# Transformer block: FP4-weight GELU feed-forward and causal sixteen-head attention

A Trainium2 kernel in raw Bass, and a series of changes to it. Each change is traced through the code, then its result is given.

The kernel keeps the activations `x` in SBUF and runs a feed-forward part, which unpacks FP4 weight pieces group by group, and an attention part over 16 heads. Matrix products with weights are split into high and low float32r halves. In attention each head has 40 score tiles in four blocks: the tensor queue writes scores into three PSUM banks, and the scalar queue's `exps` writes probabilities into `probs`, a ring of 12 slots. The tensor queue then accumulates values and sums into `out_bank`, `take_out` copies each finished block into `heads_out`, and for every head but the last the sync queue stores it to DRAM. Semaphore counts such as `probs_ready`, `out_ready`, `out_free` and `out_stored` order the queues, some of them seeded by a gpsimd `memset`.

## The inputs

The reference program's inputs, by name, type and shape:

~~~text
L0_attn_x: float32 [1, 2048, 512]
L0_attn_w_qkv: float32 [1536, 512]
L0_attn_b_qkv: float32 [1536]
L0_attn_w_out: float32 [512, 512]
L0_attn_b_out: float32 [512]
L0_ffn_gate_W_packed: int32 [4096, 256]
L0_ffn_gate_scales: float32 [4096, 16]
L0_ffn_up_W_packed: int32 [4096, 256]
L0_ffn_up_scales: float32 [4096, 16]
L0_ffn_down_W_packed: int32 [512, 2048]
L0_ffn_down_scales: float32 [512, 128]
~~~

## The kernel

This version passes the check below. Parts that the changes do not touch are left out, as marked.

~~~python
from contextlib import ExitStack
import concourse.bass as bass
from concourse import mybir
ALU = mybir.AluOpType
ACT = mybir.ActivationFunctionType
AX = mybir.AxisListType
F32 = mybir.dt.float32
F32R = mybir.dt.float32r
F16 = mybir.dt.float16
BF16 = mybir.dt.bfloat16
I32 = mybir.dt.int32
P = 128
TOKENS = 2048
D = 512
KT = D // P
TB = 512
NTB = TOKENS // TB
MLP = 4096
GROUP = 256
NGROUP = MLP // GROUP
PIECE = 512
NPIECE = 3
GATE, UP, DOWN = 0, 1, 2
FP4_BLOCK = 32
SCALE_ROWS = 8
HEADS = 16
HD = D // HEADS
TT = TOKENS // P
SM_SCALE = 1.0 / float(HD) ** 0.5
EPS = 1e-5
CODE = 2.0 ** 14
GELU_A = 0.044715
GELU_C = 0.7978845608028654
FFN_BACK = CODE * CODE * CODE * 0.25
MASKED = -1e30
def f32(ap):
    return ap.bitcast(F32)
def cols(i, n):
    return slice(i * n, (i + 1) * n)
def split_products(pe, out, w_high, w_low, x_high, x_low, first, last):
    pe.matmul(out, w_high, x_high, start=first, stop=False, skip_group_check=True)
    pe.matmul(out, w_high, x_low, start=False, stop=False, skip_group_check=True)
    return pe.matmul(out, w_low, x_high, start=False, stop=last, skip_group_check=True)
QUARTERS = TB // P
def quarter(j):
    return slice(j * HD, (j + 1) * HD)
class NormConstants:
    def __init__(self, nc, ctx):
        self.averager = ctx.enter_context(nc.sbuf_tensor("averager", [P, HD], F32))
        self.eps = ctx.enter_context(nc.sbuf_tensor("eps", [P, 1], F32))
        self.spreaders = ctx.enter_context(nc.sbuf_tensor("spreaders", [P, QUARTERS, P], F32))
        self.mean = ctx.enter_context(nc.sbuf_tensor("mean", [P, P], F32))
        self.std = ctx.enter_context(nc.sbuf_tensor("std", [P, P], F32))
        self.ready = ctx.enter_context(nc.semaphore("constants_ready"))
# ... lines 55 to 61 left out
    def wait(self, engine):
        engine.wait_ge(self.ready, 3 + QUARTERS)
class Norm:
    def __init__(self, nc, ctx, tag, x, x_high, x_low, centred, squares, constants, mean_bank, var_bank, x_loaded):
        def sem(name):
            return ctx.enter_context(nc.semaphore(f"{tag}_{name}"))
# ... lines 68 to 84 left out
        self.low_ready = sem("low_ready")
    def quarter_sums(self, pe, bank, tile, k):
        for j in range(QUARTERS):
            last = pe.matmul(bank[quarter(j), 0:P], self.averager[:], tile[:, cols(j, P)],
# ... lines 89 to 95 left out
    def sums(self, pe, tb):
# ... lines 97 to 100 left out
        for k in range(KT):
            last = self.quarter_sums(pe, self.mean_bank[tb % 2], self.x[:, k, cols(tb, TB)], k)
        last.then_inc(self.sums_ready, 1)
    def take_mean(self, act, tb):
        act.wait_ge(self.sums_ready, tb + 1)
        if tb >= 1:
            act.wait_ge(self.mean_ready, tb)
        act.activation(self.mean[:], self.mean_bank[tb % 2][:, 0:P], ACT.Copy).then_inc(self.mean_taken, 1)
    def spread_mean(self, pe, tb):
        pe.wait_ge(self.mean_taken, tb + 1)
# ... lines 111 to 125 left out
    def variance(self, pe, tb):
        if tb >= 2:
            pe.wait_ge(self.normed_ready, KT * (tb - 1))
        for k in range(KT):
            pe.wait_ge(self.squares_ready, KT * tb + k + 1)
            last = self.quarter_sums(pe, self.var_bank[tb % 2], self.squares[:, k, :], k)
        last.then_inc(self.variance_ready, 1)
    def standard_deviation(self, act, tb):
        act.wait_ge(self.variance_ready, tb + 1)
# ... lines 135 to 144 left out
    def scale(self, dve, tb):
        dve.wait_ge(self.spread_ready, tb + 1)
        for k in range(KT):
            tile = self.centred[tb % 2][:, k, :]
            dve.tensor_tensor(tile, tile, self.var_bank[tb % 2], ALU.mult).then_inc(self.normed_ready, 1)
    def high(self, act, tb):
        for k in range(KT):
            act.wait_ge(self.normed_ready, KT * tb + k + 1)
            act.activation(self.x_high[:, k, cols(tb, TB)], self.centred[tb % 2][:, k, :], ACT.Copy)\
               .then_inc(self.high_ready, 1)
# ... lines 155 to 159 left out
def ffn(nc, tag, x, bank, constants, packed, scales, x_in, x_out):
    with ExitStack() as ctx:
        def sb(name, shape, dtype):
            return ctx.enter_context(nc.sbuf_tensor(f"{tag}_{name}", shape, dtype))
        def sem(name):
            return ctx.enter_context(nc.semaphore(f"{tag}_{name}"))
# ... lines 166 to 171 left out
        with ExitStack() as overlaid:
            def norm_sb(name, shape):
                return overlaid.enter_context(nc.sbuf_tensor(f"{tag}_{name}", shape, F32))
# ... lines 175 to 209 left out
        def _(sp):
            def load_words(g, piece):
                sp.dma_start(words[:, piece, :], packed[g, piece]).then_inc(words_loaded[piece], 16)
                sp.dma_start(word_scales[:, piece, :],
                             scales[g, piece].unsqueeze(1).broadcast_to([SCALE_ROWS, P // SCALE_ROWS, PIECE]))\
                  .then_inc(words_loaded[piece], 16)
            if x_in is not None:
                sp.dma_start(x[:, :, cols(0, TB)], x_in[:, :, cols(0, TB)]).then_inc(x_loaded[0], 16)
            for piece in range(NPIECE):
                load_words(0, piece)
            if x_in is not None:
                for tb in range(1, NTB):
                    sp.dma_start(x[:, :, cols(tb, TB)], x_in[:, :, cols(tb, TB)]).then_inc(x_loaded[tb], 16)
            with sp.Fori(1, NGROUP) as g:
                for piece in range(NPIECE):
                    sp.wait_ge(weight_ready, NPIECE * g + (piece + 1 - NPIECE))
                    load_words(g, piece)
            if x_out is not None:
                for tb in range(NTB):
                    for k in range(KT):
                        st = NTB * (NGROUP - 1) + tb
                        sp.wait_ge(down_free, KT * st + KT + k + 1)
                        sp.dma_start(x_out[:, k, cols(tb, TB)], x[:, k, cols(tb, TB)]).then_inc(stored, 16)
                sp.wait_ge(stored, 16 * NTB * KT)
        @block.tensor
        def _(pe):
            def gate_up_part(gg, s, tb, m, piece, first=False, norm=False):
# ... lines 237 to 250 left out
                if piece == UP:
                    last.then_inc(gate_up_ready, 1)
            def gate_up_tile(gg, s, tb, m, norm=False):
                gate_up_part(gg, s, tb, m, GATE, norm=norm)
# ... lines 255 to 258 left out
            def down(gg, s, tb):
# ... lines 260 to 262 left out
                for k in range(KT):
                    pe.wait_ge(down_free, 32 * gg + (16 * s + 4 * tb + k + 1))
                    for m in range(2):
                        last = split_products(
                            pe, down_bank[k], w_high[s][:, m, DOWN, cols(k, P)],
                            w_low[s][:, m, DOWN, cols(k, P)],
                            inner[:, tb % 2, m, 0, :], inner[:, tb % 2, m, 1, :], m == 0, m == 1)
                    last.then_inc(down_ready, 1)
            def group(gg, s, last_group):
                for tb in range(NTB):
# ... lines 273 to 319 left out
        def _(dve):
            def unpack(gg, s, piece, first=False):
# ... lines 322 to 340 left out
                dve.tensor_tensor(weight[:, q % 2, :, :], halves,
                                  word_scales[:, piece, :].unsqueeze(1).broadcast_to([P, 2, PIECE]),
                                  ALU.mult).then_inc(weight_ready, 1)
            def gelu_tiles(gg, s, tb, tiles=range(2), first=False):
                for m in tiles:
                    i = 8 * s + 2 * tb + m
# ... lines 347 to 359 left out
            def add_down(gg, s, tb):
                for k in range(KT):
                    dve.wait_ge(down_ready, 32 * gg + (16 * s + 4 * tb + k + 1))
                    dve.scalar_tensor_tensor(out=x[:, k, cols(tb, TB)], in0=down_bank[k],
                                             scalar=FFN_BACK, in1=x[:, k, cols(tb, TB)],
                                             op0=ALU.mult, op1=ALU.add).then_inc(down_free, 1)
            def group(gg, s, last_group):
                for tb in range(NTB):
# ... lines 368 to 417 left out
        def _(act):
            def weight_high(gg, s, piece):
                q = 3 * s + piece
                act.wait_ge(weight_ready, 6 * gg + (q + 1))
                act.activation(w_high[s][:, :, piece, :], weight[:, q % 2, :, :], ACT.Copy)\
                   .then_inc(w_high_ready, 1)
            def gelu_tiles(gg, s, tb, tiles=range(2), after_down=None):
                for m in tiles:
                    i = 8 * s + 2 * tb + m
# ... lines 427 to 432 left out
                    if after_down is not None:
                        act.wait_ge(down_ready, KT * (after_down + 1))
                    act.activation(inner[:, tb % 2, m, 0, :], product[m], ACT.Copy).then_inc(inner_high_ready, 1)
            def group(gg, s, last_group):
                for tb in range(NTB):
# ... lines 438 to 482 left out
        def _(pool):
            def weight_low(gg, s, piece):
                q = 3 * s + piece
                pool.wait_ge(w_high_ready, 6 * gg + (q + 1))
                pool.tensor_tensor(w_low[s][:, :, piece, :], weight[:, q % 2, :, :],
                                   f32(w_high[s][:, :, piece, :]), ALU.subtract).then_inc(w_low_ready, 1)
            def gelu_tiles(gg, s, tb, tiles=range(2)):
                for m in tiles:
                    pool.wait_ge(inner_high_ready, 16 * gg + (8 * s + 2 * tb + m + 1))
                    pool.tensor_tensor(inner[:, tb % 2, m, 1, :], product[m],
                                       f32(inner[:, tb % 2, m, 0, :]), ALU.subtract)\
                        .then_inc(inner_low_ready, 1)
            def group(gg, s, last_group):
                for tb in range(NTB):
                    if tb < NTB - 1:
                        gelu_tiles(gg, s, tb + 1)
                    elif not last_group:
                        gelu_tiles(gg + s, 1 - s, 0)
                    if tb < NPIECE and not last_group:
                        weight_low(gg + s, 1 - s, tb)
            weight_low(0, 0, GATE)
            n.low(pool, 0)
            weight_low(0, 0, UP)
            n.low(pool, 1)
            gelu_tiles(0, 0, 0)
            gelu_tiles(0, 0, 1, [0])
            n.low(pool, 2)
            weight_low(0, 0, DOWN)
            gelu_tiles(0, 0, 1, [1])
            n.low(pool, 3)
            gelu_tiles(0, 0, 2)
            weight_low(0, 1, GATE)
            weight_low(0, 1, UP)
            gelu_tiles(0, 0, 3)
            weight_low(0, 1, DOWN)
            gelu_tiles(0, 1, 0)
            group(0, 1, False)
            with pool.Fori(1, NGROUP // 2 - 1) as gg:
                group(gg, 0, False)
                group(gg, 1, False)
            group(NGROUP // 2 - 1, 0, False)
            group(NGROUP // 2 - 1, 1, True)
BLOCKS = (3, 2, 1, 0)
TILES = [(b, kt) for b in BLOCKS for kt in range(4 * b + 4)]
RANK = {b: BLOCKS.index(b) for b in BLOCKS}
CHUNKS = [(b, qt, c) for b in BLOCKS for qt in range(4 * b, 4 * b + 4) for c in range(b + 1)]
SLOTS = len(TILES)
FIRST_OF_BLOCK = [[tile[0] for tile in TILES].index(b) for b in BLOCKS]
LAST_CHUNK = {b: max(m for m in range(SLOTS) if CHUNKS[m][0] == b) for b in BLOCKS}
OUT_DONE = [max(t for t in range(SLOTS) if TILES[t][0] == b) for b in BLOCKS]
NOUT = len(BLOCKS)
SCORE_BANKS = 3
BATCH = 4
AHEAD = BATCH
RING = 3 * BATCH
DIAGONAL_TILES = [t for t in range(SLOTS) if TILES[t][1] >= 4 * TILES[t][0]]
BATCHES = SLOTS // BATCH
ROWS_AT = {3: 0, 19: 3, 31: 2, 39: 1}
OWN_ROWS = (0,)
ITEMS = [item for t in range(SLOTS)
         for item in [("chunk", t)] + ([("rows", ROWS_AT[t])] if t in ROWS_AT else [])]
ITEMS_BEFORE = [item for item in ITEMS if item[0] == "chunk" or item[1] not in OWN_ROWS]
MAX_BANKS = 4
DIAGONAL = [m for m in range(SLOTS) if CHUNKS[m][2] == CHUNKS[m][0]]
def rows_of_values(q):
    return quarter(QUARTERS - 1 - q)
def rows_of_sums(q, last_head):
    return rows_of_values(q) if last_head else quarter(q)
def diagonal_rounds():
    for r in range(BATCH + 1):
        for lane in range(QUARTERS):
            q = QUARTERS - 1 - lane
            if r <= q:
                yield "values", q, r
            else:
                yield "sums", lane, r - q - 1
def place_of(s, item):
    during = s if item[0] == "rows" and item[1] in OWN_ROWS else s - 1
    if during < 0:
        return ITEMS_BEFORE.index(item)
    return len(ITEMS_BEFORE) + len(ITEMS) * during + ITEMS.index(item)
def item_at(place):
    if place < len(ITEMS_BEFORE):
        return ITEMS_BEFORE[place], 0
    during, i = divmod(place - len(ITEMS_BEFORE), len(ITEMS))
    return ITEMS[i], during + (ITEMS[i][0] == "chunk" or ITEMS[i][1] not in OWN_ROWS)
def max_bank_of(s, item):
    return place_of(s, item) % MAX_BANKS
class Heads:
    STACK = 3 * HD
    ROWS = STACK + 2
    LOAD = 7 * 16
    def __init__(self, nc, ctx, max_bank, qk_parts, v_parts):
        def sb(name, shape, dtype):
            return ctx.enter_context(nc.sbuf_tensor(name, shape, dtype))
        def sem(name):
            return ctx.enter_context(nc.semaphore(name))
        self.queries, self.keys, self.values = [], [], []
        with ExitStack() as overlaid:
            self.norm_centred = overlaid.enter_context(nc.sbuf_tensor("qkv_centred", [P, 2, KT, TB], F32))
# ... lines 583 to 596 left out
        with ExitStack() as overlaid:
            self.wv = overlaid.enter_context(nc.sbuf_tensor("wv", [P, KT, D], F32))
            self.wv_high = overlaid.enter_context(nc.sbuf_tensor("wv_high", [P, KT, D], F32R))
            self.wv_low = overlaid.enter_context(nc.sbuf_tensor("wv_low", [P, KT, D], F32R))
# ... lines 601 to 611 left out
    def add_slot(self, nc, ctx):
        i = len(self.queries)
        self.queries.append(ctx.enter_context(nc.sbuf_tensor(f"queries{i}", [self.ROWS, TOKENS], F32R)))
        self.keys.append(ctx.enter_context(nc.sbuf_tensor(f"keys{i}", [self.ROWS, TOKENS], F32R)))
        self.values.append(ctx.enter_context(nc.sbuf_tensor(f"values{i}", [P, TT, HD], F32)))
    def fill_ones(self, engine, i):
        engine.memset(f32(self.keys[i][self.STACK:self.ROWS, :]), 1.0).then_inc(self.constants_ready, 1)
        if i == 0:
            engine.memset(self.ones[:], 1.0).then_inc(self.constants_ready, 1)
    def load(self, sp, h, i):
        for part, row in ((0, 0), (1, HD), (0, 2 * HD)):
# ... lines 623 to 629 left out
    def wait_for_max_bank(self, pe, hp, s, item):
# ... lines 631 to 636 left out
        else:
            pe.wait_ge(self.rows_ready, 12 * hp + (NTB * s + RANK[j] + 1))
    def max_chunk(self, pe, hp, s, m):
        b, qt, c = CHUNKS[m]
# ... lines 641 to 646 left out
        last = pe.matmul(out[:, 0:width], self.queries[i][0:self.STACK, cols(qt, P)],
                         self.keys[i][0:self.STACK, c * TB:c * TB + width], start=True, stop=True,
                         skip_group_check=True)
        last.then_inc(self.max_scores_ready, 1)
    def rows(self, pe, hp, s, b, alone=False):
        pe.wait_ge(self.max_parts_ready, 12 * hp + (4 * s + RANK[b] + 1))
        if not alone:
            self.wait_for_max_bank(pe, hp, s, ("rows", b))
        for j in range(4):
            last = pe.matmul(self.max_bank[max_bank_of(s, ("rows", b))][0:2, cols(j, P)],
                             self.max_parts[:, b % 2, j, :], self.ident_r[:],
                             start=True, stop=True, skip_group_check=True)
        last.then_inc(self.rows_in_bank, 1)
    def take_max(self, dve, hp, s, m):
        b, qt, c = CHUNKS[m]
# ... lines 662 to 689 left out
    def store_rows(self, act, hp, s, b):
        act.wait_ge(self.rows_in_bank, 12 * hp + (4 * s + RANK[b] + 1))
        act.activation(self.queries[s % 3][self.STACK:self.ROWS, cols(b, TB)],
                       self.max_bank[max_bank_of(s, ("rows", b))][0:2, :], ACT.Copy).then_inc(self.rows_ready, 1)
FIRST_MAXIMA = 2 * NTB + 7
LEFT_TO_LAST = 3
# ... lines 696 to 702 left out
def project_in(nc, x, bank, constants, w_v, b_v, w_qk, b_qk, qk_parts, v_parts, heads):
    with ExitStack() as ctx:
        def sb(name, shape, dtype):
            return ctx.enter_context(nc.sbuf_tensor(name, shape, dtype))
        def sem(name):
            return ctx.enter_context(nc.semaphore(name))
        ITEM_BANKS = 4
        NTILES = 2 * KT
# ... lines 711 to 739 left out
        def _(sp):
            sp.dma_start(wv[:], w_v).then_inc(wv_loaded, 16)
            sp.dma_start(v_bias[:], b_v.partition_broadcast(P)).then_inc(bias_loaded, 16)
            sp.dma_start(qk_bias[:], b_qk).then_inc(bias_loaded, 16)
            sp.dma_start(wt[:], w_qk.rearrange("e p k o -> p e k o")).then_inc(wt_loaded, 16)
            for tt in range(TT):
                sp.wait_ge(full_ready, tt + 1)
                sp.dma_start(v_parts[:, :, tt, :].rearrange("h p c -> p h c"),
                             f32(parts[:, tt % ITEM_BANKS, 0, :]).rearrange("p (h c) -> p h c", c=HD))\
                  .then_inc(stored[tt % ITEM_BANKS], 16)
            def store_tile(ep, s, tb):
                sp.wait_ge(part_low_ready, 8 * ep + (4 * s + tb + 1))
                sp.dma_start(
                    qk_parts[:, bass.ds(P * ep + s * D, P), cols(tb, TB)].rearrange("l e t -> e l t"),
                    f32(parts[:, tb])).then_inc(stored[tb], 16)
            for s in range(2):
                for tb in range(NTB):
                    store_tile(0, s, tb)
            for i in range(ITEM_BANKS):
                sp.wait_ge(stored[i], 16 * (TT + 2 * NTB) // ITEM_BANKS)
            heads.load(sp, 0, 0)
            for s in range(2):
                for tb in range(NTB):
                    store_tile(1, s, tb)
            heads.load(sp, 1, 1)
            with sp.Fori(2, NTILES // 2) as ep:
                for s in range(2):
                    for tb in range(NTB):
                        store_tile(ep, s, tb)
            for s in range(ITEM_BANKS):
                sp.wait_ge(stored[s], 16 * (TT + NTILES * NTB) // ITEM_BANKS)
        @block.tensor
        def _(pe):
            def value_items(tts):
                for tt in tts:
# ... lines 775 to 777 left out
                    for k in range(KT):
# ... lines 779 to 784 left out
                        last = pe.matmul(bank[tt % ITEM_BANKS], x_high[:, k, cols(tt, P)], wv_low[:, k, :],
                                         start=False, stop=(k == KT - 1))
                    last.then_inc(item_ready, 1)
            n.sums(pe, 0)
            n.spread_mean(pe, 0)
# ... lines 790 to 811 left out
            for ep in range(NTILES // 2):
                for s in range(2):
                    pe.wait_ge(wt_low_ready, 2 * ep + (s + 1))
                    for tb in range(NTB):
                        pe.wait_ge(full_ready, 8 * ep + (TT + 4 * s + tb - ITEM_BANKS + 1))
                        for k in range(KT):
                            last = split_products(pe, bank[tb], wt_high[s][:, k, :], wt_low[s][:, k, :],
                                                  x_high[:, k, cols(tb, TB)], x_low[:, k, cols(tb, TB)],
                                                  k == 0, k == KT - 1)
                        last.then_inc(item_ready, 1)
                        for kind, j in head_items_after(ep, s, tb):
                            if kind == "chunk":
# ... lines 824 to 880 left out
        def _(act):
            def tile_high(ep, s):
                act.wait_ge(item_ready, 8 * ep + (TT + 4 * (s - 1)))
                act.activation(wt_high[s][:], wt[:, bass.ds(2 * ep + s, 1), :, :].rearrange("p o k c -> p (o k) c"),
                               ACT.Copy).then_inc(wt_high_ready, 1)
            def pair(ep, last_pair):
                for s in range(2):
                    if not (last_pair and s == 1):
                        tile_high(ep + s, 1 - s)
                    for tb in range(NTB):
                        i = TT + 4 * s + tb
                        act.wait_ge(full_ready, 8 * ep + (i + 1))
                        act.wait_ge(stored[tb], 32 * ep + 16 * (i // ITEM_BANKS))
                        act.activation(parts[:, tb, 0, :], full[:, tb % 2, :], ACT.Copy)\
                           .then_inc(part_high_ready, 1)
                        for kind, j in head_items_after(ep, s, tb):
                            if kind == "rows":
                                heads.store_rows(act, 0, 0, j)
            n.take_mean(act, 0)
            n.take_mean(act, 1)
            act.wait_ge(wv_loaded, 16)
            act.activation(wv_high[:], wv[:], ACT.Copy).then_inc(wv_high_ready, 1)
            n.square(act, 0)
            n.standard_deviation(act, 0)
            n.take_mean(act, 2)
            n.square(act, 1)
            n.take_mean(act, 3)
            n.high(act, 0)
            n.standard_deviation(act, 1)
            n.square(act, 2)
            n.high(act, 1)
            n.standard_deviation(act, 2)
            n.square(act, 3)
            n.high(act, 2)
            act.wait_ge(wt_loaded, 16)
            act.activation(wt_high[0][:], wt[:, 0, :, :], ACT.Copy).then_inc(wt_high_ready, 1)
            n.standard_deviation(act, 3)
            n.high(act, 3)
            for ep in range(NTILES // 2):
                pair(ep, ep == NTILES // 2 - 1)
        @block.gpsimd
        def _(pool):
            def tile_low(ep, s):
                pool.wait_ge(wt_high_ready, 2 * ep + (s + 1))
                pool.tensor_tensor(wt_low[s][:],
                                   wt[:, bass.ds(2 * ep + s, 1), :, :].rearrange("p o k c -> p (o k) c"),
                                   f32(wt_high[s][:]), ALU.subtract)\
                    .then_inc(wt_low_ready, 1)
            def pair(ep, last_pair):
                for s in range(2):
                    if not (last_pair and s == 1):
                        tile_low(ep + s, 1 - s)
                    for tb in range(NTB):
                        pool.wait_ge(part_high_ready, 8 * ep + (4 * s + tb + 1))
                        pool.tensor_tensor(parts[:, tb, 1, :], full[:, tb % 2, :],
                                           f32(parts[:, tb, 0, :]), ALU.subtract).then_inc(part_low_ready, 1)
            pool.wait_ge(wv_high_ready, 1)
            pool.tensor_tensor(wv_low[:], wv[:], f32(wv_high[:]), ALU.subtract).then_inc(wv_low_ready, 1)
            n.low(pool, 0)
            n.low(pool, 1)
            n.low(pool, 2)
            n.low(pool, 3)
            tile_low(0, 0)
            pool.memset(heads.ident[:], 0.0).then_inc(heads.filled, 1)
            pool.memset(heads.key_mask[:], 0.0).then_inc(heads.filled, 1)
            pool.memset(heads.query_mask[:], 0.0).then_inc(heads.filled, 1)
            pool.wait_ge(heads.filled, 3)
            pool.affine_select(out=heads.ident[:], in_=heads.ident[:], compare_op=ALU.not_equal, fill=1.0, base=0,
                               pattern=[[-1, P]], channel_multiplier=1).then_inc(heads.filled, 1)
            pool.affine_select(out=heads.key_mask[:], in_=heads.key_mask[:], compare_op=ALU.is_ge, fill=MASKED, base=0,
                               pattern=[[1, P]], channel_multiplier=-1).then_inc(heads.filled, 1)
            pool.affine_select(out=heads.query_mask[:, TB - P:TB], in_=heads.query_mask[:, TB - P:TB],
                               compare_op=ALU.is_ge, fill=MASKED, base=0, pattern=[[-1, P]],
                               channel_multiplier=1).then_inc(heads.filled, 1)
            with pool.Fori(0, NTILES // 2 - 1) as ep:
                pair(ep, False)
            pair(NTILES // 2 - 1, True)
HPT = P // HD
EARLY_HEADS = range(0, HEADS - HPT)
LATE_HEADS = range(HEADS - HPT, HEADS - 1)
LAST = HEADS - 1
LATE_K = KT - 1
STEPS = [(b, k) for b in (3, 2, 1) for k in range(LATE_K)] + [(3, LATE_K), (2, LATE_K)]
STEPS += [(0, k) for k in range(LATE_K)] + [(1, LATE_K), (0, LATE_K)]
STEPS_AT = {1: [0], 2: [1], 3: [2], 4: [3], 5: [4], 6: [5], 7: [6, 7], 8: [8, 9], 9: [10]}
BEHIND = range(11, len(STEPS))
UNITS = 8
LAST_OF_GROUP = [2, 5, 8, 9, 10, 13, 14, 15]
LAST_HEAD_OUT = (3, 2, 1, 0)
SCALED = [0, 1, 2, 3, 4, 5, 6, 7, 8, 9, "block 3", 10, 11, 12, "block 2", 13, 14, 15, "block 1", "block 0"]
# ... lines 971 to 975 left out
class OutProjection:
    def __init__(self, nc, ctx):
        def sb(name, shape, dtype):
            return ctx.enter_context(nc.sbuf_tensor(name, shape, dtype))
        def sem(name):
            return ctx.enter_context(nc.semaphore(name))
        self.wo_high = sb("wo_high", [P, KT, D], F32R)
        with ExitStack() as overlaid:
            self.wo = overlaid.enter_context(nc.sbuf_tensor("wo", [P, KT, D], F32))
# ... lines 985 to 987 left out
        with ExitStack() as overlaid:
            self.from_heads = overlaid.enter_context(nc.sbuf_tensor("from_heads", [P, UNITS, TB], F32))
# ... lines 990 to 1023 left out
def move_sums(queue, o, dram, heads, to_chip, moved):
    tile, per_row = o.inverse_tile(heads)
    rows = dram[heads[0]:heads[-1] + 1].rearrange("h t -> (h t)").rearrange("(a t) -> a t", t=per_row)
    queue.dma_start(tile if to_chip else rows, rows if to_chip else tile).then_inc(moved, 16)
def attention(nc, x, bank, o_heads, sums, inverses, w_out, b_out, heads, o):
    with ExitStack() as ctx:
        def sb(name, shape, dtype):
            return ctx.enter_context(nc.sbuf_tensor(name, shape, dtype))
        def sem(name):
            return ctx.enter_context(nc.semaphore(name))
        heads.add_slot(nc, ctx)
        ROWS, queries, keys, values = heads.ROWS, heads.queries, heads.keys, heads.values
        probs = sb("probs", [P, RING, TB], F32)
        heads_out = sb("heads_out", [P, NOUT, 2, P], F32)
        start = sb("start", [P, 7], F32)
        score_bank, out_bank = bank[0:SCORE_BANKS], bank[SCORE_BANKS]
        scores_ready = sem("scores_ready")
        probs_ready = sem("probs_ready")
        out_ready = sem("out_ready")
        out_free = sem("out_free")
        out_stored = [sem(f"out_stored{e}") for e in range(NOUT)]
        block = ctx.enter_context(nc.Block())
        @block.sync
        def _(sp):
            def store(h0, s):
                for e in range(NOUT):
                    b = BLOCKS[e]
                    sp.wait_ge(out_free, NOUT * h0 + (NOUT * s + e + 1 + 1))
                    for q in range(QUARTERS):
                        sp.dma_start(o_heads[bass.ds(h0 * HD + s * HD, HD), b * TB + q * P:b * TB + (q + 1) * P],
                                     heads_out[rows_of_values(q), e, 0, :]).then_inc(out_stored[e], 16)
                    sp.dma_start(sums[bass.ds(h0 + s, 1), cols(b, TB)].rearrange("o (q t) -> (o q) t", q=QUARTERS),
                                 heads_out[0:P:HD, e, 1, :]).then_inc(out_stored[e], 16)
            def wait_for_stores(heads_stored):
                for e in range(NOUT):
                    sp.wait_ge(out_stored[e], 80 * (heads_stored + 1))
            heads.load(sp, 2, 2)
            sp.dma_start(o.wo[:], w_out).then_inc(o.wo_loaded, 16)
            sp.dma_start(o.out_bias[:], b_out).then_inc(o.bias_loaded, 16)
            for hp in range(HEADS // 3 - 1):
                for s in range(3):
                    store(3 * hp, s)
# ... lines 1066 to 1078 left out
            store(HEADS - 4, 2)
            wait_for_stores(LAST)
            move_sums(sp, o, sums, LATE_HEADS, True, o.sums_loaded)
            sp.wait_ge(o.inverse_ready, 2)
# ... lines 1083 to 1089 left out
        def _(pe):
            def score_bank_of(s, u):
                return score_bank[(SLOTS * s + u) % SCORE_BANKS]
            def scores(hp, s, u, first=False):
                b, kt = TILES[u]
                i = s % 3
                if u in FIRST_OF_BLOCK:
                    pe.wait_ge(heads.rows_ready, 12 * hp + (4 * s + RANK[b] + 1))
                    if s == 2 and u == 0:
                        pe.wait_ge(heads.constants_ready, 7)
                if not (first and u < SCORE_BANKS):
                    pe.wait_ge(probs_ready, 120 * hp + (SLOTS * s + u - SCORE_BANKS + 1))
                q0 = max(b * TB, kt * P)
                width = (b + 1) * TB - q0
                last = pe.matmul(score_bank_of(s, u)[:, 0:width], keys[i][0:ROWS, cols(kt, P)],
                                 queries[i][0:ROWS, q0:q0 + width], start=True, stop=(kt < 4 * b),
                                 skip_group_check=True)
                if kt < 4 * b:
                    last.then_inc(scores_ready, 1)
            def masks(s, u):
                for v in (u - 1, u):
                    pe.matmul(score_bank_of(s, v)[:, 0:P], heads.ident_b[:], heads.key_mask_b[:],
                              start=False, stop=True, skip_group_check=True).then_inc(scores_ready, 1)
            def value_lane(s, t, q):
                b, kt = TILES[t]
                col = (q - max(0, kt - 4 * b)) * P
                return pe.matmul(out_bank[rows_of_values(q), 0:P], values[s % 3][:, kt, :],
                                 probs[:, (SLOTS * s + t) % RING, col:col + P], start=(t in FIRST_OF_BLOCK),
                                 stop=(t in OUT_DONE), skip_group_check=True)
            def sum_lane(tile, q, j, last_head=False):
                col = (q - j) * P
                return pe.matmul(out_bank[rows_of_sums(q, last_head), P:2 * P], heads.ones[:],
                                 tile[:, col:col + P], start=False, stop=False, skip_group_check=True)
            def meet_batch(hp, s, i, last_head=False):
                t0 = BATCH * i
                tiles = [probs[:, (SLOTS * s + t0 + j) % RING, :] for j in range(BATCH)]
                if t0 in FIRST_OF_BLOCK:
                    pe.wait_ge(out_free, 3 * NOUT * hp + (NOUT * s + FIRST_OF_BLOCK.index(t0) + 1))
                pe.wait_ge(probs_ready, 120 * hp + (SLOTS * s + t0 + BATCH))
                diagonal = t0 in DIAGONAL_TILES
                if diagonal and not last_head:
                    for kind, q, j in diagonal_rounds():
                        last = value_lane(s, t0 + j, q) if kind == "values" else sum_lane(tiles[j], q, j)
                else:
                    for j in range(BATCH):
                        for q in range(j if diagonal else 0, QUARTERS):
                            last = value_lane(s, t0 + j, q)
                    for j in range(BATCH):
                        for q in range(j if diagonal else 0, QUARTERS):
                            last = sum_lane(tiles[j], q, j if diagonal else 0, last_head)
                if t0 + BATCH - 1 in OUT_DONE:
                    last.then_inc(out_ready, 1)
            def masks_of(s, u, in_batch):
                if u in DIAGONAL_TILES and u % 2 == 1 and (u % BATCH == BATCH - 1) == in_batch:
                    masks(s, u)
            def head(hp, s):
                for t in range(SLOTS):
                    of, u = divmod(t + AHEAD, SLOTS)
                    scores(hp, s + of, u)
                    masks_of(s + of, u, False)
                    heads.max_chunk(pe, hp, s + 1, t)
                    if t in ROWS_AT:
                        heads.rows(pe, hp, s + (ROWS_AT[t] not in OWN_ROWS), ROWS_AT[t])
                    masks_of(s + of, u, True)
                    if t % BATCH == BATCH - 1:
                        meet_batch(hp, s, t // BATCH)
            def project(n):
# ... lines 1157 to 1160 left out
                if n == 0:
                    pe.wait_ge(o.wo_low_ready, 1)
                    pe.wait_ge(heads.max_taken, SLOTS * HEADS)
                    pe.wait_ge(heads.rows_ready, NTB * HEADS)
                for f in range(KT):
                    if first and g >= 1 and g != 6:
                        pe.wait_ge(o.x_updated, KT * (5 if g == 7 else g - 1) + f + 1)
                    split_products(pe, bank[f if g == 6 else 4 + f], o.wo_high[:, k, cols(f, P)],
                                   o.wo_low[:, k, cols(f, P)], o.normed_high[:, n % UNITS, :],
                                   o.normed_low[:, n % UNITS, :], first, n == LAST_OF_GROUP[g])\
                        .then_inc(o.tile_done, 1)
            def last_head(hp):
                for t in range(SLOTS):
                    u = t + AHEAD
                    if u < SLOTS:
                        scores(hp, 0, u)
                        masks_of(0, u, False)
                    if t in ROWS_AT and ROWS_AT[t] in OWN_ROWS:
                        heads.rows(pe, hp, 0, ROWS_AT[t], alone=True)
                    if u < SLOTS:
                        masks_of(0, u, True)
                    if t % BATCH == BATCH - 1:
                        for n in STEPS_AT.get(t // BATCH, []):
                            project(n)
                        meet_batch(hp, 0, t // BATCH, last_head=True)
                for n in BEHIND:
                    project(n)
# ... lines 1188 to 1194 left out
        def _(dve):
# ... lines 1196 to 1200 left out
            heads.fill_ones(dve, 2)
            def scale(n):
                unit = n % UNITS
                dve.wait_ge(o.unit_loaded[unit], 32 * (n // UNITS + 1))
                tile = o.from_heads[0:o.rows(n), unit, :]
                dve.tensor_tensor(tile, tile, o.inverse[0:o.rows(n), unit, :], ALU.mult).then_inc(o.scaled, QUARTERS)
            def last_head_out(b):
                e = RANK[b]
                n = STEPS.index((b, LATE_K))
                dve.wait_ge(out_free, NOUT * LAST + e + 1 + 1)
                dve.reciprocal(o.last_inverse[:, cols(e, P)], heads_out[:, e, 1, :]).then_inc(o.last_inverse_ready, 1)
                dve.wait_ge(o.last_inverse_ready, LAST_HEAD_OUT.index(b) + 1)
                for q in range(QUARTERS):
                    dve.tensor_tensor(o.from_heads[P - HD:P, n % UNITS, cols(q, P)],
                                      heads_out[rows_of_values(q), e, 0, :],
                                      o.last_inverse[rows_of_values(q), cols(e, P)], ALU.mult).then_inc(o.scaled, 1)
            def update(g):
                n = LAST_OF_GROUP[g]
                b, k = STEPS[n]
                if g == 0:
                    dve.wait_ge(o.bias_loaded, 16)
                for f in range(KT):
                    dve.wait_ge(o.tile_done, KT * n + f + 1)
                    tile = x[:, f, cols(b, TB)]
                    product = bank[f if g == 6 else 4 + f]
                    if k == LATE_K:
                        dve.tensor_tensor(tile, product, tile, ALU.add).then_inc(o.x_updated, 1)
                    else:
                        dve.scalar_tensor_tensor(out=tile, in0=product, scalar=o.out_bias[:, f:f + 1], in1=tile,
                                                 op0=ALU.add, op1=ALU.add).then_inc(o.x_updated, 1)
            def invert(hs, moved):
                tile, _ = o.inverse_tile(hs)
                dve.wait_ge(o.sums_loaded, 16 * moved)
                dve.reciprocal(tile, tile).then_inc(o.inverse_ready, 1)
            for hp in range(HEADS // 3 - 1):
                for s in range(3):
# ... lines 1237 to 1259 left out
            scale(15)
            update(4)
            last_head_out(1)
            last_head_out(0)
            update(5)
            update(6)
            update(7)
        @block.scalar
        def _(act):
            def exps(hp, s, u):
                b, kt = TILES[u]
                width = TB - max(0, kt * P - b * TB)
                act.wait_ge(scores_ready, 120 * hp + (SLOTS * s + u + 1))
                act.activation(probs[:, (SLOTS * s + u) % RING, 0:width],
                               score_bank[(SLOTS * s + u) % SCORE_BANKS][:, 0:width],
                               ACT.Exp, scale=SM_SCALE).then_inc(probs_ready, 1)
            def take_out(hp, s, e):
                act.wait_ge(out_ready, 3 * NOUT * hp + (NOUT * s + e + 1))
                act.wait_ge(out_stored[e], 240 * hp + 80 * (s + 1))
                act.activation(heads_out[:, e, :, :], out_bank[:, 0:2 * P], ACT.Copy).then_inc(out_free, 1)
            def take_outs(hp, s, t):
                if t in OUT_DONE:
                    take_out(hp, s, OUT_DONE.index(t))
            def head(hp, s):
                for t in range(SLOTS):
                    of, u = divmod(t + AHEAD, SLOTS)
                    exps(hp, s + of, u)
                    if t in ROWS_AT:
                        heads.store_rows(act, hp, s + (ROWS_AT[t] not in OWN_ROWS), ROWS_AT[t])
                    if t % BATCH == BATCH - 1:
                        take_outs(hp, s, t)
            def high(n):
                act.wait_ge(o.scaled, scaled_at(n))
                act.activation(o.normed_high[:, n % UNITS, :], o.from_heads[:, n % UNITS, :], ACT.Copy)\
                   .then_inc(o.scaled_high, 1)
            def last_head(hp):
                for t in range(SLOTS):
                    if t + AHEAD < SLOTS:
                        exps(hp, 0, t + AHEAD)
                    if t in ROWS_AT and ROWS_AT[t] in OWN_ROWS:
                        heads.store_rows(act, hp, 0, ROWS_AT[t])
                    if t % BATCH == BATCH - 1:
                        for n in STEPS_AT.get(t // BATCH + 1, BEHIND[:3]):
                            high(n)
                        take_outs(hp, 0, t)
                for n in BEHIND[3:]:
                    high(n)
            for u in range(AHEAD):
                exps(0, 0, u)
            with act.Fori(0, HEADS // 3) as hp:
                for s in range(3):
                    head(hp, s)
            act.wait_ge(o.wo_loaded, 16)
            act.activation(o.wo_high[:], o.wo[:], ACT.Copy).then_inc(o.wo_high_ready, 1)
            last_head(HEADS // 3)
        @block.gpsimd
        def _(pool):
            pool.memset(start[:, 0:1], 0.0).then_inc(out_free, 1)
            for e in range(NOUT):
                pool.memset(start[:, e + 1:e + 2], 0.0).then_inc(out_stored[e], 80)
            pool.wait_ge(o.wo_high_ready, 1)
            pool.tensor_tensor(o.wo_low[:], o.wo[:], f32(o.wo_high[:]), ALU.subtract).then_inc(o.wo_low_ready, 1)
            for n in range(len(STEPS)):
                pool.wait_ge(o.scaled_high, n + 1)
                pool.tensor_tensor(o.normed_low[:, n % UNITS, :], o.from_heads[:, n % UNITS, :],
                                   f32(o.normed_high[:, n % UNITS, :]), ALU.subtract).then_inc(o.scaled_low, 1)
def attend(nc, x, bank, constants, w_v, b_v, w_qk, b_qk, w_out, b_out, qk_parts, v_parts, o_heads, sums, inverses):
    with ExitStack() as ctx:
        heads = Heads(nc, ctx, bank[4:8], qk_parts, v_parts)
        project_in(nc, x, bank, constants, w_v, b_v, w_qk, b_qk, qk_parts, v_parts, heads)
        o = OutProjection(nc, ctx)
        attention(nc, x, bank, o_heads, sums, inverses, w_out, b_out, heads, o)
def build(nc, x_in, packed, scales, w_v, b_v, w_qk, b_qk, w_out, b_out, out):
    def scratch(name, shape):
        return nc.dram_tensor(name, shape, F32, kind="Internal").ap()
# ... lines 1335 to 1339 left out
    with ExitStack() as ctx:
        x = ctx.enter_context(nc.sbuf_tensor("x", [P, KT, TOKENS], F32))
        psum = ctx.enter_context(nc.psum_tensor("psum", [P, 8, TB], F32))
# ... lines 1343 to 1382 left out
def kernel(**inputs):
# ... lines 1384 to 1388 left out
    args = [nc.dram_tensor(name, a.shape, mybir.dt.from_np(a.dtype), kind="ExternalInput").ap()
            for name, a in arrays.items()]
    out = nc.dram_tensor("out", (P, KT, TOKENS), F32, kind="ExternalOutput").ap()
# ... lines 1392 to 1396 left out
~~~

## The check

Each version is built for the chip and then run in the instruction-level simulator with its race detector on. The run must end, and the outputs must be finite and agree with the reference within bounds. A version can fail by a data race (a PSUM bank conflict among them), a semaphore race, a deadlock, NaN or inf, wrong values, a read of memory that it has not written, or a refusal by the build. The simulator fills memory that was never written with NaN and refuses most reads of bytes that still belong to an earlier tile.

## Change 1, to the kernel above

~~~diff
--- before.py
+++ after.py
@@ -537,6 +537,7 @@
 RING = 3 * BATCH
 DIAGONAL_TILES = [t for t in range(SLOTS) if TILES[t][1] >= 4 * TILES[t][0]]
 BATCHES = SLOTS // BATCH
+QUADS = [i for i in range(BATCHES) if BATCH * i not in DIAGONAL_TILES]
 ROWS_AT = {3: 0, 19: 3, 31: 2, 39: 1}
 OWN_ROWS = (0,)
 ITEMS = [item for t in range(SLOTS)
@@ -1035,6 +1036,7 @@
         ROWS, queries, keys, values = heads.ROWS, heads.queries, heads.keys, heads.values
         probs = sb("probs", [P, RING, TB], F32)
         heads_out = sb("heads_out", [P, NOUT, 2, P], F32)
+        quads = sb("quads", [P, 2, TB], F32)
         start = sb("start", [P, 7], F32)
         score_bank, out_bank = bank[0:SCORE_BANKS], bank[SCORE_BANKS]
         scores_ready = sem("scores_ready")
@@ -1042,6 +1044,8 @@
         out_ready = sem("out_ready")
         out_free = sem("out_free")
         out_stored = [sem(f"out_stored{e}") for e in range(NOUT)]
+        quad_steps = sem("quad_steps")
+        quads_met = sem("quads_met")
         block = ctx.enter_context(nc.Block())
         @block.sync
         def _(sp):
@@ -1120,6 +1124,12 @@
                 col = (q - j) * P
                 return pe.matmul(out_bank[rows_of_sums(q, last_head), P:2 * P], heads.ones[:],
                                  tile[:, col:col + P], start=False, stop=False, skip_group_check=True)
+            def meet_quad(hp, s, i):
+                c = QUADS.index(i)
+                pe.wait_ge(quad_steps, 54 * hp + 18 * (s + 1) + 3 * (c + 1))
+                for q in range(QUARTERS):
+                    last = sum_lane(quads[:, c % 2, :], q, 0)
+                last.then_inc(quads_met, 1)
             def meet_batch(hp, s, i, last_head=False):
                 t0 = BATCH * i
                 tiles = [probs[:, (SLOTS * s + t0 + j) % RING, :] for j in range(BATCH)]
@@ -1128,15 +1138,20 @@
                 pe.wait_ge(probs_ready, 120 * hp + (SLOTS * s + t0 + BATCH))
                 diagonal = t0 in DIAGONAL_TILES
                 if diagonal and not last_head:
-                    for kind, q, j in diagonal_rounds():
+                    for n, (kind, q, j) in enumerate(diagonal_rounds()):
+                        if n == BATCH * QUARTERS and i - 1 in QUADS:
+                            meet_quad(hp, s, i - 1)
                         last = value_lane(s, t0 + j, q) if kind == "values" else sum_lane(tiles[j], q, j)
                 else:
                     for j in range(BATCH):
                         for q in range(j if diagonal else 0, QUARTERS):
                             last = value_lane(s, t0 + j, q)
-                    for j in range(BATCH):
-                        for q in range(j if diagonal else 0, QUARTERS):
-                            last = sum_lane(tiles[j], q, j if diagonal else 0, last_head)
+                    if last_head:
+                        for j in range(BATCH):
+                            for q in range(j if diagonal else 0, QUARTERS):
+                                last = sum_lane(tiles[j], q, j if diagonal else 0, last_head)
+                if i - 1 in QUADS and not diagonal and not last_head:
+                    meet_quad(hp, s, i - 1)
                 if t0 + BATCH - 1 in OUT_DONE:
                     last.then_inc(out_ready, 1)
             def masks_of(s, u, in_batch):
@@ -1266,9 +1281,12 @@
             update(7)
         @block.scalar
         def _(act):
-            def exps(hp, s, u):
+            def exps(hp, s, u, summed=True):
                 b, kt = TILES[u]
                 width = TB - max(0, kt * P - b * TB)
+                i = u // BATCH - RING // BATCH
+                if u % BATCH == 0 and summed and i % BATCHES in QUADS:
+                    act.wait_ge(quad_steps, 54 * hp + 18 * (s + i // BATCHES + 1) + 3 * (QUADS.index(i % BATCHES) + 1))
                 act.wait_ge(scores_ready, 120 * hp + (SLOTS * s + u + 1))
                 act.activation(probs[:, (SLOTS * s + u) % RING, 0:width],
                                score_bank[(SLOTS * s + u) % SCORE_BANKS][:, 0:width],
@@ -1295,7 +1313,7 @@
             def last_head(hp):
                 for t in range(SLOTS):
                     if t + AHEAD < SLOTS:
-                        exps(hp, 0, t + AHEAD)
+                        exps(hp, 0, t + AHEAD, summed=False)
                     if t in ROWS_AT and ROWS_AT[t] in OWN_ROWS:
                         heads.store_rows(act, hp, 0, ROWS_AT[t])
                     if t % BATCH == BATCH - 1:
@@ -1305,7 +1323,7 @@
                 for n in BEHIND[3:]:
                     high(n)
             for u in range(AHEAD):
-                exps(0, 0, u)
+                exps(0, 0, u, summed=False)
             with act.Fori(0, HEADS // 3) as hp:
                 for s in range(3):
                     head(hp, s)
@@ -1314,9 +1332,27 @@
             last_head(HEADS // 3)
         @block.gpsimd
         def _(pool):
+            def add_quad(hp, s, i):
+                c = QUADS.index(i)
+                total = quads[:, c % 2, :]
+                steps = 54 * hp + 18 * (s + 1) + 3 * c
+                tiles = [probs[:, (SLOTS * s + BATCH * i + j) % RING, :] for j in range(BATCH)]
+                pool.wait_ge(quads_met, 18 * hp + (6 * s + c + 1))
+                pool.wait_ge(probs_ready, 120 * hp + (SLOTS * s + BATCH * i + 2))
+                pool.tensor_tensor(total, tiles[0], tiles[1], ALU.add).then_inc(quad_steps, 1)
+                for j in (2, 3):
+                    pool.wait_ge(quad_steps, steps + j - 1)
+                    pool.wait_ge(probs_ready, 120 * hp + (SLOTS * s + BATCH * i + j + 1))
+                    pool.tensor_tensor(total, total, tiles[j], ALU.add).then_inc(quad_steps, 1)
             pool.memset(start[:, 0:1], 0.0).then_inc(out_free, 1)
             for e in range(NOUT):
                 pool.memset(start[:, e + 1:e + 2], 0.0).then_inc(out_stored[e], 80)
+            pool.memset(start[:, 5:6], 0.0).then_inc(quad_steps, 18)
+            pool.memset(start[:, 6:7], 0.0).then_inc(quads_met, 2)
+            for hp in range(HEADS // 3):
+                for s in range(3):
+                    for i in QUADS:
+                        add_quad(hp, s, i)
             pool.wait_ge(o.wo_high_ready, 1)
             pool.tensor_tensor(o.wo_low[:], o.wo[:], f32(o.wo_high[:]), ALU.subtract).then_inc(o.wo_low_ready, 1)
             for n in range(len(STEPS)):
~~~

The change has `add_quad` on the pool queue add the four tiles of each non-diagonal batch into `quads`, which `meet_quad` sums in one pass for all heads but the last. Two things are to be checked: whether `exps` overwrites a `probs` slot only after `add_quad` has read it, and whether the `quads_met` counts keep each half of `quads` intact until `meet_quad` has read it.

`RING` is 12, three batches, so `exps` overwrites the slots of batch `i = u // BATCH - RING // BATCH`, a negative i meaning the preceding head. `QUADS` is [0, 1, 2, 4, 5, 7]. Numbering quads k = 6 * head + c, the seed of 18 and three chained adds bring `quad_steps` to 18 + 3(k + 1). `exps` waits for 21 at u = 12 of head 0 (k = 0) and for 36 at u = 0 of head 1 (k = 5): the counts after the adds that read those slots. The last head's u = 0 waits for 288 = 18 + 3 * 90. Later `summed=False` calls have no `add_quad` reader.

Quad k uses half k % 2, last used by quad k - 2. `add_quad` waits for `quads_met` of k + 1; with the seed of 2 that means k - 1 `meet_quad` calls, number k - 2 included. The increment sits on the last matmul, and the Trainium skill's "TensorE: Matmul & The Clock Gate" has matmuls complete in program order. Quad k thus needs a `meet_quad` issued earlier than its own and `probs_ready` for its own batch, whose scores the tensor queue also issues before that quad's `meet_quad` and whose `exps` wait for no later quad, so no cycle forms.

Verdict: it passes the check.

Result: the version passed the check.

## Change 2, on top of change 1

~~~diff
--- before.py
+++ after.py
@@ -1323,7 +1323,7 @@
                 for n in BEHIND[3:]:
                     high(n)
             for u in range(AHEAD):
-                exps(0, 0, u, summed=False)
+                exps(0, 0, u)
             with act.Fori(0, HEADS // 3) as hp:
                 for s in range(3):
                     head(hp, s)
~~~

The change drops `summed=False` from the `exps` calls ahead of the head loop, so that the first of them can wait on `quad_steps`. Two things are to be checked: whether the negative `i` at `u = 0` gives a `quad_steps` count that is reached before any `add_quad` runs, and whether the `memset` that seeds `quad_steps` depends on nothing that these `exps` calls must first produce.

At u = 0, `i = u // BATCH - RING // BATCH` is -3, `i % BATCHES` is 7, and 7 stands at index 5 of `QUADS` = [0, 1, 2, 4, 5, 7]. With hp = 0, s = 0 and `i // BATCHES` = -1, the count is 18 * (0 - 1 + 1) + 3 * (5 + 1) = 18. The line `pool.memset(start[:, 5:6], 0.0).then_inc(quad_steps, 18)` raises `quad_steps` to exactly 18, while the first add of `add_quad` would make it 19. At u = 1, 2 and 3 the test `u % BATCH == 0` is false, so those calls add no wait.

On the gpsimd queue five memsets precede that line: one on column 0 of `start` and four on columns 1 to 4. None has a wait, and none reads `probs` or a score bank. The first gpsimd wait of this block is `quads_met` inside `add_quad`, followed there by `probs_ready`; both come after the seed in the queue. So `exps` at u = 0 is released without any probability having been written, and these calls then supply the first `probs_ready` counts for which `add_quad` waits.

Verdict: it passes the check.

Result: the version passed the check.

## Change 3, on top of change 1

~~~diff
--- before.py
+++ after.py
@@ -1313,7 +1313,7 @@
             def last_head(hp):
                 for t in range(SLOTS):
                     if t + AHEAD < SLOTS:
-                        exps(hp, 0, t + AHEAD, summed=False)
+                        exps(hp, 0, t + AHEAD)
                     if t in ROWS_AT and ROWS_AT[t] in OWN_ROWS:
                         heads.store_rows(act, hp, 0, ROWS_AT[t])
                     if t % BATCH == BATCH - 1:
~~~

The change drops `summed=False` from the `exps` call in the scalar queue's `last_head`, so that the last head's `exps` can wait on `quad_steps`. Two things are to be checked: whether a negative `i` early in the last head selects a count that the preceding head's `add_quad` calls reach, and whether `quad_steps` reaches each count selected once `i` is zero or more.

In the scalar queue's `last_head` the call is `exps(hp, 0, t + AHEAD)`, so u starts at 4. The two negative values that meet `u % BATCH == 0` are i = -2 at u = 4 and i = -1 at u = 8. Modulo 10 they give 8 and 9, and `QUADS` is [0, 1, 2, 4, 5, 7], so neither selects a wait. Negative i does no harm.

At t = 8, u = 12 and i = 0, which is in `QUADS` at index 0. With hp = 5 the wait is 54 * 5 + 18 * 1 + 3 = 291. `quad_steps` has a seed of 18, and `add_quad` runs for `range(HEADS // 3)` = 5, times 3 heads, times 6 quads, each adding 3: 18 + 270 = 288. No other line raises it.

The scalar queue parks there with `probs_ready` at 600 + 12 = 612. `scores` at u = 15 waits for 600 + 15 - 3 + 1 = 613, so the tensor queue cannot pass t = 11. `high(2)`, due on the scalar queue at t = 11, is never issued, and the gpsimd queue waits for `scaled_high` of 3. Nothing can supply the missing three steps.

Verdict: it deadlocks.

Result: the version deadlocked.

~~~text
DeadlockException: Deadlock detected!
simulate(): machine quiescent with 58 timeline(s) still parked — deadlock:
  core 0 I-10753: parked on SemWait { wait: SyncWait { sync_type: semaphore, id: 192, ant_name: Some("out_tile_done"), wait_mode: sem_ge_imm, wait_value: Some(9), wait_reg: None }, receive_overhead_ns: 7 }
  core 0 I-10755: parked on DeviceAcquire { device: Engine { engine: DVE, component: WAIT_STAGE }, role: OTHER, parts: DeviceParts { mask: 65535, mode: 0 } }
  core 0 I-10757: parked on DeviceAcquire { device: Engine { engine: DVE, component: WAIT_STAGE }, role: OTHER, parts: DeviceParts { mask: 65535, mode: 0 } }
  core 0 I-10759: parked on DeviceAcquire { device: Engine { engine: DVE, component: WAIT_STAGE }, role: OTHER, parts: DeviceParts { mask: 65535, mode: 0 } }
[cut]
~~~
